# A change to a kernel

A Trainium2 kernel in raw Bass. Each change is traced through the code before it is run; then its result is given, and at the end why.

## The inputs

From the reference program:

~~~python
kernel_name = 'mk_adaln_d1_jaxref_r8_9651f8'
~~~

The reference program's inputs, by name, type and shape:

~~~text
L0_attn_x: float32 [16, 256, 128]
L0_attn_Wq: float32 [128, 128]
L0_attn_bq: float32 [128]
L0_attn_Wk: float32 [128, 128]
L0_attn_bk: float32 [128]
L0_attn_Wv: float32 [128, 128]
L0_attn_bv: float32 [128]
L0_attn_Wo: float32 [128, 128]
L0_attn_bo: float32 [128]
L0_attn_W1: float32 [128, 512]
L0_attn_b1: float32 [512]
L0_attn_W2: float32 [512, 128]
L0_attn_b2: float32 [128]
L0_attn_g1: float32 [128]
L0_attn_beta1: float32 [128]
L0_attn_g2: float32 [128]
L0_attn_beta2: float32 [128]
L0_ffn_W_r: float32 [128, 128]
L0_ffn_W_k: float32 [128, 128]
L0_ffn_W_v: float32 [128, 128]
L0_ffn_mu_r: float32 [128]
L0_ffn_mu_k: float32 [128]
L0_c: float32 [16, 128]
L0_wmod: float32 [128, 768]
~~~

## The kernel

This version passes the check below. Parts that the changes do not touch are left out, as marked.

~~~python
from contextlib import ExitStack
import numpy as np
import concourse.bass as bass
from concourse import mybir
F32 = mybir.dt.float32
BF16 = mybir.dt.bfloat16
ALU = mybir.AluOpType
ACT = mybir.ActivationFunctionType
S, L, D = 16, 256, 128
NC = L // 128
H, DH = 16, 8
FF = 4
# ... lines 13 to 22 stand in the diff
            return ctx.enter_context(nc.sbuf_tensor(name, shape, dt))
        def sem(name):
            return ctx.enter_context(nc.semaphore(name))
        banks = [ctx.enter_context(nc.psum_tensor(f"bank{i}", [128, 512], F32)) for i in range(8)]
        kqvo = sb("kqvo", [128, 4, D])
        wk, wq, wv, wo = (kqvo[:, i, :] for i in range(4))
        w12 = sb("w12", [128, 2, FF * 128])
        w1, w2 = w12[:, 0, :], w12[:, 1, :].rearrange("p (f d) -> p f d", f=FF)
        mix_w = sb("mix_w", [128, 3, D])
        wrT, wkT, wvT = (mix_w[:, i, :] for i in range(3))
        cols = sb("cols", [128, COLS])
        wmod = sb("wmod", [128, 6 * D])
        ident = sb("ident", [128, 128])
        ones = sb("ones", [128, 1])
        headmask = sb("headmask", [128, H, DH])
        power = sb("power", [128, NC])
# ... lines 39 to 41 left out
        b1_cols = sb("b1_cols", [128, FF])
        beta1_b2 = sb("beta1_b2", [128, 1])
# ... lines 44 to 48 left out
        modT = sb("modT", [128, KINDS, S])
# ... lines 50 to 58 left out
        high = [sb(f"high{i}", [3, D], BF16) for i in range(2)]
# ... lines 60 to 67 stand in the diff
        k_sb = sb("k_sb", [128, NC, D])
# ... lines 69 to 74 left out
        ksum = a_sb[:, D:D + 1]
        kv_raw = sb("kv_raw", [128, D])
# ... lines 77 to 81 left out
        ny = sb("ny", [128, NC, D])
        x1T = sb("x1T", [128, L])
        hid = sb("hid", [128, FF, L])
        z1 = sb("z1", [128, NC, D])
        xb = sb("xb", [128, NC, D])
        x2 = [sb(f"x2_{p}", [128, NC, D]) for p in range(2)]
        n3 = sb("n3", [128, NC, D])
        keepT = sb("keepT", [128, 2, L])
        mixT = sb("mixT", [128, 2, L])
# ... lines 91 to 99 stand in the diff
        vare = {n: sb(f"vare_{n}", [128, NC]) for n in NORMS}
        rstd = {n: sb(f"rstd_{n}", [128, NC]) for n in NORMS}
        x_in = [sem(f"x_in{i}") for i in range(3)]
        cols_loaded, kq_loaded = sem("cols_loaded"), sem("kq_loaded")
# ... lines 104 to 112 stand in the diff
        cols_mm, bv_mm, bias_mm, b1_mm = map(sem, ("cols_mm", "bv_mm", "bias_mm", "b1_mm"))
        bq_ok, b1_ok = sem("bq_ok"), sem("b1_ok")
        parts, cols_ok, bv_ok = sem("parts"), sem("cols_ok"), sem("bv_ok")
        gate_ok, shift_cols = sem("gate_ok"), sem("shift_cols")
# ... lines 117 to 119 left out
        (hT_ok, x1T_ok, expk_ok, expq_ok, attT_ok, hida_ok, hidb_ok, keep_ok, a_ok, tanh_ok, reluk_ok, ksq_ok) = map(
            sem, ("hT_ok x1T_ok expk_ok expq_ok attT_ok hida_ok hidb_ok keep_ok a_ok tanh_ok reluk_ok "
                 "ksq_ok").split())
        (n1_ok, ny_ok, n3_ok, k_ok, q_ok, wvm_ok, kvr_ok, den_ok, rden_ok, att_ok, z1_ok, x2_ok, mix_ok,
         prod_ok) = map(sem, ("n1_ok ny_ok n3_ok k_ok q_ok wvm_ok kvr_ok den_ok rden_ok att_ok z1_ok x2_ok mix_ok "
# ... lines 125 to 131 stand in the diff
        x_dram = a["x"].rearrange("s (c p) d -> p (s c) d", p=128)
        out_dram = out.rearrange("s (c p) d -> s p c d", p=128)
# ... lines 134 to 145 stand in the diff
            count = min(count, most)
            if count > 0:
                eng.wait_ge(signal, count)
        block = ctx.enter_context(nc.Block())
        @block.sync
        def _(sp):
            sp.dma_start(x_all[:, 0:NC, :], x_dram[:, 0:NC, :]).then_inc(x_in[0], 16)
            sp.dma_start(wmod[:, 0:2 * D], a["wmod"][:, 0:2 * D]).then_inc(wmod_loaded[0], 16)
            sp.dma_start(kqvo[:, 0:2, :], a["kqvo"][:, 0:2, :]).then_inc(kq_loaded, 16)
            sp.dma_start(kqvo[:, 2:4, :], a["kqvo"][:, 2:4, :]).then_inc(wvo_loaded, 16)
            sp.dma_start(x_all[:, NC:4 * NC, :], x_dram[:, NC:4 * NC, :]).then_inc(x_in[1], 16)
            sp.dma_start(wmod[:, 2 * D:], a["wmod"][:, 2 * D:]).then_inc(wmod_loaded[1], 16)
# ... lines 158 to 199 stand in the diff
            act.wait_ge(const_dve, 2)
            nc.scalar.activation(table_load[:, :], neg1[:, :], ACT.Tanh)
            act.dma_start(bias3[:, :], a["bk"].rearrange("(a d) -> a d", a=1).broadcast_to([3, D])).then_inc(bias_loaded, 16)
            act.wait_ge(cols_loaded, 16)
            nc.scalar.activation(tanh_c[:, :], cols[:, 0:S], ACT.Tanh, scale=0.5).then_inc(tanh_c_ok, 1)
            act.dma_start(mix_w[:, :, :], a["mix_w"]).then_inc(mix_loaded, 16)
# ... lines 206 to 211 stand in the diff
                    need(act, y_mm, sa - 1)
                    need(act, hT_mm, sa + 1)
                    nc.scalar.activation(hT[t % 2][:, :], banks[0][:, 0:L], ACT.Identity, scale=mod_col(CA, sa),
                                         bias=mod_col(SABO, sa)).then_inc(hT_ok, 1)
                if live(t - 2):
                    need(act, x1T_mm, sd + 1)
                    nc.scalar.activation(x1T[:, :], banks[7][:, 0:L], ACT.Identity, scale=cols[:, G1:G1 + 1],
                                         bias=beta1_b2[:, :]).then_inc(x1T_ok, 1)
                if live(t - 4):
                    need(act, mix_ok, sc)
# ... lines 222 to 232 stand in the diff
                    if t == 0:
# ... lines 234 to 260 left out
                if live(t - 4):
# ... lines 262 to 267 left out
                    nc.scalar.activation(tanh_r[:, :, :], chunked(banks[4]), ACT.Tanh, scale=0.5).then_inc(tanh_ok, 1)
                if t == 1:
                    act.wait_ge(gates_turned, 1)
# ... lines 271 to 278 stand in the diff
            nc.gpsimd.memset(headmask[:, :, :], 1.0).then_inc(const_pool, 1)
# ... lines 280 to 289 left out
            def norm_scale(name, count):
                need(pool, mv_ok[name], count)
                nc.gpsimd.tensor_tensor(vare[name][:, :], mv[name][:, :, 1], eps[:, :], ALU.add).then_inc(vare_ok[name], 1)
# ... lines 293 to 308 stand in the diff
                    nc.gpsimd.tensor_tensor(k_pair[:, :], k_sb[:, 0, :], k_sb[:, 1, :], ALU.add).then_inc(pair_ok, 1)
                y_first = t == S
                if y_first:
                    norm_scale("ny", sb_ + 1)
                if live(t - 3):
                    norm_scale("n3", sp_ + 1)
                if live(t):
                    need(pool, a_ok, sa + 1)
                    nc.gpsimd.tensor_tensor(kvs[:, D:D + H], headmask[:, :, 0], ksum.broadcast_to([128, H]),
                                            ALU.mult).then_inc(s16_ok, 1)
                if live(t - 1) and not y_first:
                    norm_scale("ny", sb_ + 1)
                if live(t):
                    need(pool, kvr_ok, sa + 1)
                    nc.gpsimd.tensor_tensor(kvs[:, 0:D], kv_raw[:, :], headmask[:, :, :].rearrange("p h d -> p (h d)"),
# ... lines 324 to 341 stand in the diff
            nc.vector.memset(ones[:, :], 1.0).then_inc(const_dve, 1)
            nc.vector.memset(neg1[:, :], -1.0).then_inc(const_dve, 1)
            nc.vector.memset(ones3[:, :], 0.0).then_inc(const_dve, 1)
            nc.vector.memset(eps[:, :], EPS_LN).then_inc(const_dve, 1)
# ... lines 346 to 349 left out
            def norm_stats(name, source):
                for c in range(NC):
                    ins = nc.vector.bn_stats(stats[name][:, c, :], source(c))
                ins.then_inc(stats_ok[name], 1)
            def norm_mv(name, count=None):
                if count is not None:
                    dve.wait_ge(const_dve, 1)
                    need(dve, stats_ok[name], count)
                for c in range(NC):
                    ins = nc.vector.bn_aggr(mv[name][:, c, :], stats[name][:, c, :])
                ins.then_inc(mv_ok[name], 1)
# ... lines 361 to 419 left out
            def shift_columns():
                dve.wait_ge(cols_ok, 2)
                for i in range(2):
                    mu = cols[:, MU + i:MU + i + 1]
                    nc.vector.tensor_scalar(modT[:, FIRST + i, :], modT[:, SB, :], mu, None, ALU.mult)
                    last = nc.vector.tensor_scalar(modT[:, MOVE + i, :], modT[:, CB, :], mu, None, ALU.mult)
                last.then_inc(shift_cols, 1)
                dve.wait_ge(shift_cols, 1)
                nc.vector.tensor_tensor(modT[:, KEEP:KEEP + 2, :], modT[:, CB:CB + 1, :].broadcast_to([128, 2, S]),
                                        modT[:, MOVE:MOVE + 2, :], ALU.subtract).then_inc(shift_cols, 1)
            def take_n3(t):
# ... lines 431 to 463 stand in the diff
                y = chunked(banks[1])
                z = chunked(banks[6])
                x2_p = x2[(t - 3) % 2]
                step_end(t - 1)
                def q_elu():
# ... lines 469 to 478 stand in the diff
                        last = nc.vector.tensor_tensor(att[:, c, :].rearrange("p (h d) -> p h d", h=H),
                                                       u[:, c, 0:D].rearrange("p (h d) -> p h d", h=H),
                                                       rden[:, c, :].unsqueeze(2).broadcast_to([128, H, DH]), ALU.mult)
                    last.then_inc(att_ok, 1)
# ... lines 483 to 499 left out
                if live(t - 1):
                    need(dve, den_ok, sb_ + 1)
# ... lines 502 to 516 stand in the diff
                    need(dve, expk_ok, sa + 1)
# ... lines 518 to 530 stand in the diff
                    norm_stats("n3", lambda c: x2_p[:, c, :])
                    if y_first:
                        norm_mv("ny", sb_ + 1)
                if t == 1:
# ... lines 535 to 548 stand in the diff
                    next_n1()
# ... lines 550 to 553 left out
                if live(t - 1) and not y_first:
                    norm_mv("ny", sb_ + 1)
                if t == 1:
# ... lines 557 to 569 stand in the diff
                if t == 1:
                    dve.wait_ge(b1_mm, 1)
# ... lines 572 to 578 stand in the diff
            def keep_warm(count):
                for _ in range(count):
                    nc.tensor.matmul(banks[7][:, 0:128], warm[:, :], warm[:, :], start=True, stop=True)
# ... lines 582 to 613 left out
            def transpose_in(bank, tile, signal):
                for c in range(NC):
                    last = nc.tensor.transpose(bank[:, c * 128:(c + 1) * 128], tile[:, c, :], ident[:, :])
                last.then_inc(signal, 1)
# ... lines 618 to 620 left out
            def feed_forward_out(f0, f1):
                for f in range(f0, f1):
                    for c in range(NC):
                        last = nc.tensor.matmul(banks[6][:, c * D:(c + 1) * D], hid[:, f, c * 128:(c + 1) * 128], w2[:, f, :],
                                                start=False, stop=(f == FF - 1 and c == NC - 1))
                return last
            def n3_transposes(t):
                sc = t - 4
                need(pe, n3_ok, sc + 1)
                need(pe, mix_ok, sc)
                transpose_in(banks[2], n3, h2T_mm)
            def mix_products(t):
                sc = t - 4
                if live(t - 4):
                    if sc == 0:
                        pe.wait_ge(mix_loaded, 16)
                    need(pe, attT_ok, sc + 4)
                    need(pe, mixk_ok, sc + 1)
                    nc.tensor.matmul(banks[0][:, 0:L], wkT, mixT[:, 1, :], start=True, stop=True).then_inc(kk_mm, 1)
                    need(pe, mix_ok, sc + 1)
                    need(pe, k_ok, sc + 5)
                    for c in range(NC):
                        last = nc.tensor.matmul(banks[4][:, c * D:(c + 1) * D], mixT[:, 0, c * 128:(c + 1) * 128], wrT,
                                                start=True, stop=True)
                    last.then_inc(r_mm, 1)
            def step(t):
# ... lines 647 to 667 left out
                if live(t - 2):
                    need(pe, ny_ok, sd + 1)
                    need(pe, hida_ok, sd)
                    transpose_in(banks[7], ny, x1T_mm)
# ... lines 672 to 683 stand in the diff
                    need(pe, q_ok, sb_ + 1)
                    need(pe, ny_ok, sb_)
                    for c in range(NC):
                        last = nc.tensor.matmul(banks[1][:, c * (D + H):(c + 1) * (D + H)], qT[:, c * 128:(c + 1) * 128],
# ... lines 688 to 736 left out
                if live(t):
                    need(pe, pair_ok, sa + 1)
                    nc.tensor.matmul(banks[3][:, D:D + 1], k_pair[:, :], ones[:, :], start=True, stop=True).then_inc(aks_mm, 1)
                    if t == 0:
                        keep_warm(2)
                if t == 1:
# ... lines 743 to 749 stand in the diff
                        need(pe, hida_ok, sd + 1)
# ... lines 751 to 754 left out
                if live(t):
                    need(pe, a_ok, sa + 1)
                    need(pe, wvm_ok, sa + 1)
# ... lines 758 to 781 stand in the diff
    nc = bacc.Bacc("TRN2", target_bir_lowering=False, num_devices=1)
    attn = {n: inputs[f"L0_attn_{n}"] for n in ("x", "Wq", "bq", "Wk", "bk", "Wv", "bv", "Wo", "bo", "W1", "b1", "W2", "b2",
# ... lines 784 to 804 left out
    scratch = {"bv": nc.dram_tensor("bv_rows_dram", (S, D), F32, kind="Internal").ap(),
               "rows": nc.dram_tensor("mod_rows_dram", (S, 3, D), F32, kind="Internal").ap()}
# ... lines 807 to 809 left out
~~~

## The check

Each version is built for the chip and then run in the instruction-level simulator with its race detector on. The run must end, and the outputs must be finite and agree with the reference within bounds. A version can fail by a data race, a semaphore race, a deadlock, NaN or inf, wrong values, a read of memory that it has not written, or a refusal by the build. The simulator fills memory that was never written with NaN and refuses most reads of bytes that still belong to an earlier tile.

## Change 1, to the kernel above

~~~diff
--- before.py
+++ after.py
@@ -13,10 +13,14 @@
 EPS_ATTN = 1e-6
 EPS_LN = 1e-5
 WARM = 8
-STEPS_DEEP = 4
+MIX_AT = 8
 G1, BETA1, MU, B1, BQ, B2, G2, BETA2, BO, COLS = (S + i for i in (0, 1, 2, 4, 8, 9, 10, 11, 12, 15))
 CA, CB, SA, SB, MOVE, KEEP, FIRST, SABO, KINDS = 0, 1, 2, 3, 4, 6, 8, 10, 11
 G_ROW, GB_ROW, GATE_ROW = range(3)
+R_W, K_W = range(2)
+BV_PARTS = ((0, 2), (2, 8), (8, 16))
+GM_PARTS = ((0, 2), (2, 6), (6, 11), (11, 16))
+LAST = S - 1
 def build(nc, a, out, scratch):
     with ExitStack() as ctx:
         def sb(name, shape, dt=F32):
@@ -60,8 +64,8 @@
         rest = sb("rest", [3, D])
         bias_parts = sb("bias_parts", [128, D], BF16)
         x_all = sb("x_all", [128, S * NC, D])
-        bv_row = [sb(f"bv_row{p}", [128, D]) for p in range(2)]
-        gm_rows = [sb(f"gm_rows{p}", [128, 3, D]) for p in range(2)]
+        bv_row = sb("bv_row", [128, S, D])
+        gm_rows = sb("gm_rows", [128, S, 3, D])
         n1 = [sb(f"n1_{p}", [128, NC, D]) for p in range(2)]
         hT = [sb(f"hT{p}", [128, L]) for p in range(2)]
         exp_k = sb("exp_k", [128, NC, D])
@@ -91,9 +95,16 @@
         tanh_r = sb("tanh_r", [128, NC, D])
         relu_k = sb("relu_k", [128, L])
         ksqT = sb("ksqT", [128, L])
-        wv_gate = sb("wv_gate", [128, D])
+        wv_gate = [sb(f"wv_gate{p}", [128, D]) for p in range(4)]
         prod = sb("prod", [128, NC, D])
-        out_sb = sb("out_sb", [128, NC, D])
+        out_sb = [sb(f"out_sb{p}", [128, NC, D]) for p in range(2)]
+        xb_last = sb("xb_last", [128, NC, D])
+        mix_now = sb("mix_now", [128, 2, D])
+        mix_prev = sb("mix_prev", [128, 2, D])
+        h2 = [sb(f"h2_{p}", [128, 1 + L]) for p in range(2)]
+        shift_n3 = sb("shift_n3", [128, NC])
+        relu_last, ksq_last = sb("relu_last", [128, L]), sb("ksq_last", [128, L])
+        tanh_last, prod_last, out_last = (sb(n, [128, NC, D]) for n in ("tanh_last", "prod_last", "out_last"))
         NORMS = ("n1", "ny", "z", "n3")
         stats = {n: sb(f"stats_{n}", [128, NC, 6]) for n in NORMS}
         mv = {n: sb(f"mv_{n}", [128, NC, 2]) for n in NORMS}
@@ -104,9 +115,10 @@
         wmod_loaded = [sem(f"wmod_loaded{i}") for i in range(2)]
         wvo_loaded, w12_loaded, mix_loaded = map(sem, ("wvo_loaded", "w12_loaded", "mix_loaded"))
         bv_loaded, bias_loaded, bv_stored, rows_stored = map(sem, ("bv_loaded", "bias_loaded", "bv_stored", "rows_stored"))
-        bv_in = [sem(f"bv_in{p}") for p in range(2)]
-        gm_in = [sem(f"gm_in{p}") for p in range(2)]
-        stored = sem("stored")
+        bv_in = [sem(f"bv_in{i}") for i in range(len(BV_PARTS))]
+        gm_in = [sem(f"gm_in{i}") for i in range(len(GM_PARTS))]
+        stored = [sem(f"stored{p}") for p in range(2)]
+        stored_last = [sem(f"stored_last{c}") for c in range(NC)]
         const_pool, const_dve = sem("const_pool"), sem("const_dve")
         tanh_c_ok, silu_ok = sem("tanh_c_ok"), sem("silu_ok")
         warm_ok, gates_turned, rows_ok = sem("warm_ok"), sem("gates_turned"), sem("rows_ok")
@@ -125,7 +137,12 @@
                               "prod_ok").split())
         stats_ok = {n: sem(f"stats_ok_{n}") for n in NORMS}
         mv_ok = {n: sem(f"mv_ok_{n}") for n in NORMS}
-        mixk_ok, last_ok = sem("mixk_ok"), sem("last_ok")
+        mixk_ok, keepk_ok = sem("mixk_ok"), sem("keepk_ok")
+        hid_last, vare_last, shift_ok, mixw_ok = map(sem, ("hid_last", "vare_last", "shift_ok", "mixw_ok"))
+        x2_last, n3_last, z_last, h2T_last, kk_last, r_last, v_last, h2_ok, relu_last_ok, ksq_last_ok, tanh_last_ok, \
+            prod_last_ok, out_last_ok = ([sem(f"{n}{c}") for c in range(NC)] for n in (
+                "x2_last n3_last z_last h2T_last kk_last r_last v_last h2_ok relu_last_ok ksq_last_ok tanh_last_ok "
+                "prod_last_ok out_last_ok").split())
         s16_ok, kv_ok, xb_ok, wvg_ok, out_ok, pair_ok = map(sem, "s16_ok kv_ok xb_ok wvg_ok out_ok pair_ok".split())
         vare_ok = {n: sem(f"vare_ok_{n}") for n in NORMS}
         rstd_ok = {n: sem(f"rstd_ok_{n}") for n in NORMS}
@@ -134,12 +151,16 @@
         def chunked(bank):
             return bank[:, 0:NC * D].rearrange("p (c d) -> p c d", c=NC)
         def steps(step):
-            for t in range(S + STEPS_DEEP):
+            for t in range(S + 1):
                 step(t)
         def live(s):
             return 0 <= s < S
         def draining(t):
             return t >= S
+        def part_of(parts, s):
+            return next(i for i, (first, end) in enumerate(parts) if first <= s < end)
+        def gate_tile(s):
+            return wv_gate[s % 4]
         def hidden_bank(t):
             return banks[3] if draining(t) else banks[6]
         def need(eng, signal, count, most=S):
@@ -158,42 +179,34 @@
             sp.wait_ge(bv_ok, 1)
             sp.dma_start(scratch["bv"], bv_rows[:, :]).then_inc(bv_stored, 16)
             sp.wait_ge(bv_stored, 16)
-            def load_bv(t):
-                if not live(t):
-                    return
-                s, p = t, t % 2
-                need(sp, kvr_ok, s - 1)
-                sp.dma_start(bv_row[p][:, :], scratch["bv"][s:s + 1, :].broadcast_to([128, D])).then_inc(bv_in[p], 16)
-            def load_gm(t):
-                if not live(t):
-                    return
-                s, p = t, t % 2
-                need(sp, wvg_ok, s - 1)
-                sp.dma_start(gm_rows[p][:, :, :],
-                             scratch["rows"][s:s + 1, :, :].broadcast_to([128, 3, D])).then_inc(gm_in[p], 16)
-            def store(t):
-                if not live(t):
-                    return
-                s = t
-                need(sp, out_ok, s + 1)
-                if s == S - 1:
-                    sp.dma_start(out_dram[s, :, 0, :], out_sb[:, 0, :]).then_inc(stored, 16)
-                else:
-                    sp.dma_start(out_dram[s:s + 1, :, :, :].squeeze(0), out_sb[:, :, :]).then_inc(stored, 16)
+            def load_bv(i):
+                first, end = BV_PARTS[i]
+                sp.dma_start(bv_row[:, first:end, :],
+                             scratch["bv"][first:end, :].unsqueeze(0).broadcast_to([128, end - first, D])).then_inc(bv_in[i], 16)
+            def load_gm(i):
+                first, end = GM_PARTS[i]
+                sp.dma_start(gm_rows[:, first:end, :, :],
+                             scratch["rows"][first:end, :, :].unsqueeze(0).broadcast_to([128, end - first, 3, D])).then_inc(
+                                 gm_in[i], 16)
             load_bv(0)
+            sp.dma_start(w12[:, :, :], a["w12"]).then_inc(w12_loaded, 16)
             load_bv(1)
-            sp.dma_start(w12[:, :, :], a["w12"]).then_inc(w12_loaded, 16)
             sp.dma_start(x_all[:, 4 * NC:, :], x_dram[:, 4 * NC:, :]).then_inc(x_in[2], 16)
+            load_bv(2)
             sp.wait_ge(rows_ok, 1)
             sp.dma_start(scratch["rows"], mod_rows[:, :, :]).then_inc(rows_stored, 16)
             sp.wait_ge(rows_stored, 16)
-            def step(t):
-                if t > 0:
-                    load_bv(t + 1)
-                load_gm(t - 2)
-                store(t - 4)
-            steps(step)
-            sp.wait_ge(stored, 16 * (S + 1))
+            for i in range(len(GM_PARTS)):
+                load_gm(i)
+            for s in range(LAST):
+                sp.wait_ge(out_ok, s + 1)
+                sp.dma_start(out_dram[s, :, :, :], out_sb[s % 2][:, :, :]).then_inc(stored[s % 2], 16)
+            sp.wait_ge(out_last_ok[0], 1)
+            sp.dma_start(out_dram[LAST, :, 0, :], out_last[:, 0, :]).then_inc(stored_last[0], 16)
+            sp.wait_ge(stored[0], 16 * (S // 2))
+            sp.wait_ge(stored[1], 16 * (S // 2 - 1))
+            for c in range(NC):
+                sp.wait_ge(stored_last[c], 16)
         @block.scalar
         def _(act):
             act.dma_start(cols[:, :], a["cols"]).then_inc(cols_loaded, 16)
@@ -206,6 +219,11 @@
             act.wait_ge(cols_ok, 1)
             def mod_col(kind, s):
                 return modT[:, kind, s:s + 1]
+            def keep_first(s):
+                nc.scalar.activation(keepT[:, :, 0:1], modT[:, FIRST:FIRST + 2, s:s + 1], ACT.Copy)
+            def keep(i, s):
+                nc.scalar.activation(keepT[:, i, 1:L], banks[2][:, 0:L - 1], ACT.Identity, scale=mod_col(KEEP + i, s),
+                                     bias=mod_col(SB, s)).then_inc((keep_ok, keepk_ok)[i], 1)
             def step(t):
                 sa, sb_, sd, sc = t, t - 1, t - 2, t - 4
                 if live(t):
@@ -222,11 +240,9 @@
                     need(act, h2T_mm, sc + 1)
                     if sc == 0:
                         act.wait_ge(shift_cols, 2)
-                    nc.scalar.activation(keepT[:, :, 0:1], modT[:, FIRST:FIRST + 2, sc:sc + 1], ACT.Copy)
-                    for i in range(2):
-                        last = nc.scalar.activation(keepT[:, i, 1:L], banks[2][:, 0:L - 1], ACT.Identity,
-                                                    scale=mod_col(KEEP + i, sc), bias=mod_col(SB, sc))
-                    last.then_inc(keep_ok, 1)
+                    keep_first(sc)
+                    keep(K_W, sc)
+                    keep(R_W, sc)
                 if live(t):
                     need(act, k_mm, sa + 1)
                     nc.scalar.activation(exp_k[:, :, :], chunked(banks[4]), ACT.Exp, bias=neg1[:, :]).then_inc(expk_ok, 1)
@@ -271,8 +287,65 @@
                     nc.scalar.activation(mod_rows[:, :, :], banks[2][0:S, D:4 * D].rearrange("p (k d) -> p k d", k=3),
                                          ACT.Copy).then_inc(rows_ok, 1)
             steps(step)
-            act.wait_ge(last_ok, 2)
-            act.dma_start(out_dram[S - 1, :, 1, :], out_sb[:, 1, :]).then_inc(stored, 16)
+            def squared_relu(bank, relu, square, part, relu_signal, signal, count):
+                nc.scalar.activation(relu[:, part], bank[:, part], ACT.Relu).then_inc(relu_signal, 1)
+                act.wait_ge(relu_signal, count)
+                nc.scalar.activation(square[:, part], relu[:, part], ACT.Square).then_inc(signal, 1)
+            s13, s14 = LAST - 2, LAST - 1
+            whole, c0, c1 = slice(0, L), slice(0, 128), slice(128, L)
+            act.wait_ge(mix_ok, s13)
+            keep_first(s13)
+            act.wait_ge(x1T_mm, S)
+            nc.scalar.activation(x1T[:, :], banks[7][:, 0:L], ACT.Identity, scale=cols[:, G1:G1 + 1],
+                                 bias=beta1_b2[:, :]).then_inc(x1T_ok, 1)
+            act.wait_ge(h2T_mm, s13 + 1)
+            keep(K_W, s13)
+            act.wait_ge(w1a_mm, S)
+            for f in range(FF):
+                if f == 2:
+                    act.wait_ge(w1b_mm, S)
+                bank = banks[3] if f >= 2 else banks[7]
+                nc.scalar.activation(hid[:, f, :], bank[:, f % 2 * L:(f % 2 + 1) * L], ACT.Relu,
+                                     bias=b1_cols[:, f:f + 1]).then_inc(hid_last, 1)
+            keep(R_W, s13)
+            act.wait_ge(shift_ok, 1)
+            for c in range(NC):
+                last = nc.scalar.activation(n3[:, c, :], x2[s14 % 2][:, c, :], ACT.Identity, scale=rstd["n3"][:, c:c + 1],
+                                            bias=shift_n3[:, c:c + 1])
+            last.then_inc(n3_ok, 1)
+            act.wait_ge(kk_mm, s13 + 1)
+            squared_relu(banks[0], relu_k, ksqT, whole, reluk_ok, ksq_ok, s13 + 1)
+            act.wait_ge(h2T_mm, s14 + 1)
+            nc.scalar.activation(h2[0][:, 1:1 + L], banks[2][:, 0:L], ACT.Identity, scale=mod_col(CB, s14),
+                                 bias=mod_col(SB, s14)).then_inc(h2_ok[0], 1)
+            act.wait_ge(r_mm, s13 + 1)
+            act.wait_ge(prod_ok, s13)
+            nc.scalar.activation(tanh_r[:, :, :], chunked(banks[4]), ACT.Tanh, scale=0.5).then_inc(tanh_ok, 1)
+            def h2_of_last(c):
+                act.wait_ge(h2T_last[c], 1)
+                nc.scalar.activation(h2[1][:, 1 + c * 128:1 + (c + 1) * 128], banks[(7, 3)[c]][:, 0:128], ACT.Identity,
+                                     scale=mod_col(CB, LAST), bias=mod_col(SB, LAST)).then_inc(h2_ok[1], 1)
+            def squared_relu_of_last(c):
+                act.wait_ge(kk_last[c], 1)
+                squared_relu(banks[(0, 2)[c]], relu_last, ksq_last, (c0, c1)[c], relu_last_ok[c], ksq_last_ok[c], 1)
+            def tanh_of_last(c):
+                act.wait_ge(r_last[c], 1)
+                nc.scalar.activation(tanh_last[:, c, :], banks[(4, 1)[c]][:, c * D:(c + 1) * D], ACT.Tanh,
+                                     scale=0.5).then_inc(tanh_last_ok[c], 1)
+            h2_of_last(0)
+            act.wait_ge(kk_mm, s14 + 1)
+            act.wait_ge(v_mm, s13 + 1)
+            squared_relu(banks[0], relu_k, ksqT, whole, reluk_ok, ksq_ok, s14 + 1)
+            h2_of_last(1)
+            act.wait_ge(r_mm, s14 + 1)
+            act.wait_ge(prod_ok, s14)
+            nc.scalar.activation(tanh_r[:, :, :], chunked(banks[4]), ACT.Tanh, scale=0.5).then_inc(tanh_ok, 1)
+            squared_relu_of_last(0)
+            tanh_of_last(0)
+            squared_relu_of_last(1)
+            tanh_of_last(1)
+            act.wait_ge(out_last_ok[1], 1)
+            act.dma_start(out_dram[LAST, :, 1, :], out_last[:, 1, :]).then_inc(stored_last[1], 16)
         @block.gpsimd
         def _(pool):
             nc.gpsimd.memset(ident[:, :], 0.0).then_inc(const_pool, 1)
@@ -293,16 +366,31 @@
                 need(pool, vare_ok[name], count)
                 nc.gpsimd.tensor_tensor(rstd[name][:, :], vare[name][:, :], power[:, :], ALU.pow).then_inc(rstd_ok[name], 1)
             norm_scale("n1", 1)
+            def gate_weights(s):
+                need(pool, v_mm, s - 3)
+                pool.wait_ge(gm_in[part_of(GM_PARTS, s)], 16)
+                nc.gpsimd.tensor_tensor(gate_tile(s)[:, :], wvT, gm_rows[:, s, GATE_ROW, :], ALU.mult).then_inc(wvg_ok, 1)
+            def x_plus_shift(s, tile):
+                pool.wait_ge(gm_in[part_of(GM_PARTS, s)], 16)
+                nc.gpsimd.tensor_tensor(tile[:, :, :], x_all[:, NC * s:NC * (s + 1), :],
+                                        gm_rows[:, s, GB_ROW:GB_ROW + 1, :].broadcast_to([128, NC, D]),
+                                        ALU.add).then_inc(xb_ok, 1)
+            def take_out(s):
+                need(pool, stored[s % 2], 16 * (s // 2), 16 * S)
+                need(pool, prod_ok, s + 1)
+                nc.gpsimd.tensor_tensor(out_sb[s % 2][:, :, :], x2[s % 2][:, :, :], prod[:, :, :], ALU.add).then_inc(out_ok, 1)
             def step(t):
                 sa, sb_, sd, sp_, sc = t, t - 1, t - 2, t - 3, t - 4
                 if live(t + 1):
                     norm_scale("n1", sa + 2)
                 if live(t - 4):
-                    need(pool, v_mm, sc)
                     if sc == 0:
                         pool.wait_ge(mix_loaded, 16)
-                    nc.gpsimd.tensor_tensor(wv_gate[:, :], wvT, gm_rows[t % 2][:, GATE_ROW, :],
-                                            ALU.mult).then_inc(wvg_ok, 1)
+                    gate_weights(sc)
+                if t == S:
+                    x_plus_shift(LAST, xb_last)
+                    for s in range(LAST - 2, S):
+                        gate_weights(s)
                 if live(t):
                     need(pool, aks_mm, sa)
                     need(pool, k_ok, sa + 1)
@@ -324,18 +412,35 @@
                                             ALU.mult).then_inc(kv_ok, 1)
                 if live(t - 2):
                     need(pool, x2_ok, sd)
-                    need(pool, gm_in[t % 2], 16 * (sd // 2 + 1), 16 * S)
-                    nc.gpsimd.tensor_tensor(xb[:, :, :], x_all[:, NC * sd:NC * (sd + 1), :],
-                                            gm_rows[t % 2][:, GB_ROW:GB_ROW + 1, :].broadcast_to([128, NC, D]),
-                                            ALU.add).then_inc(xb_ok, 1)
-                    norm_scale("z", sd + 1)
+                    x_plus_shift(sd, xb)
+                    if t < S:
+                        norm_scale("z", sd + 1)
+                    else:
+                        tail_scale("z", slice(0, NC), 1)
                 if live(t - 4):
-                    need(pool, stored, 16 * sc, 16 * S)
-                    need(pool, prod_ok, sc + 1)
-                    part = slice(0, 1) if sc == S - 1 else slice(0, NC)
-                    nc.gpsimd.tensor_tensor(out_sb[:, part, :], x2[t % 2][:, part, :], prod[:, part, :],
-                                            ALU.add).then_inc(out_ok, 1)
+                    take_out(sc)
+                if t == MIX_AT:
+                    nc.gpsimd.tensor_tensor(mix_now[:, :, :], mix_w[:, 0:2, :],
+                                            cols[:, MU:MU + 2].unsqueeze(2).broadcast_to([128, 2, D]),
+                                            ALU.mult).then_inc(mixw_ok, 1)
+                    pool.wait_ge(mixw_ok, 1)
+                    nc.gpsimd.tensor_tensor(mix_prev[:, :, :], mix_w[:, 0:2, :], mix_now[:, :, :],
+                                            ALU.subtract).then_inc(mixw_ok, 1)
+                    for i in range(2):
+                        nc.gpsimd.memset(h2[i][:, 0:1], 0.0).then_inc(mixw_ok, 1)
+            def tail_scale(name, part, count):
+                pool.wait_ge(vare_last, count)
+                nc.gpsimd.tensor_tensor(rstd[name][:, part], vare[name][:, part], power[:, part],
+                                        ALU.pow).then_inc(rstd_ok[name], 1)
             steps(step)
+            first, second = slice(0, 1), slice(1, 2)
+            tail_scale("n3", slice(0, NC), 2)
+            tail_scale("z", first, 3)
+            tail_scale("z", second, 4)
+            tail_scale("n3", first, 5)
+            tail_scale("n3", second, 6)
+            take_out(LAST - 2)
+            take_out(LAST - 1)
         @block.vector
         def _(dve):
             nc.vector.memset(warm[:, :], 1.0).then_inc(warm_ok, 1)
@@ -431,33 +536,43 @@
                 sp_ = t - 3
                 need(dve, h2T_mm, sp_)
                 normalise("n3", n3, lambda c: x2[(t - 3) % 2][:, c, :], sp_ + 1, n3_ok)
+            def centred(s):
+                z = chunked(banks[6])
+                need(dve, mv_ok["z"], s + 1)
+                dve.wait_ge(gm_in[part_of(GM_PARTS, s)], 16)
+                for c in range(NC):
+                    last = nc.vector.scalar_tensor_tensor(z1[:, c, :], z[:, c, :], mv["z"][:, c, 0:1],
+                                                          gm_rows[:, s, G_ROW, :], ALU.subtract, ALU.mult)
+                last.then_inc(z1_ok, 1)
+            def middle(s):
+                need(dve, xb_ok, s + 1)
+                need(dve, out_ok, s - 1)
+                need(dve, z1_ok, s + 1)
+                need(dve, rstd_ok["z"], s + 1)
+                for c in range(NC):
+                    last = nc.vector.scalar_tensor_tensor(x2[s % 2][:, c, :], z1[:, c, :], rstd["z"][:, c:c + 1],
+                                                          xb[:, c, :], ALU.mult, ALU.add)
+                last.then_inc(x2_ok, 1)
             def step_end(t):
                 sd, sc = t - 2, t - 4
                 z = chunked(banks[6])
                 if live(t - 2):
                     need(dve, z_mm, sd + 1)
                     norm_stats("z", lambda c: z[:, c, :])
-                z_first = t == S + 1
-                if z_first:
+                if live(t - 4):
+                    gated(sc)
+                if live(t - 2):
                     norm_mv("z", sd + 1)
-                    take_n3(t)
-                if live(t - 4):
-                    need(dve, tanh_ok, sc + 1)
-                    need(dve, v_mm, sc + 1)
-                    if sc == S - 1:
-                        dve.wait_ge(out_ok, S - 1)
-                        dve.wait_ge(stored, 16 * (S - 1))
-                        for c, signal in enumerate((prod_ok, last_ok)):
-                            nc.vector.scalar_tensor_tensor(prod[:, c, :], tanh_r[:, c, :], 1.0, banks[5][:, c * D:(c + 1) * D],
-                                                           ALU.add, ALU.mult).then_inc(signal, 1)
-                        dve.wait_ge(last_ok, 1)
-                        nc.vector.tensor_tensor(out_sb[:, 1, :], x2[(S - 1) % 2][:, 1, :], prod[:, 1, :],
-                                                ALU.add).then_inc(last_ok, 1)
-                    else:
-                        nc.vector.scalar_tensor_tensor(prod[:, :, :], tanh_r[:, :, :], 1.0, chunked(banks[5]), ALU.add,
-                                                       ALU.mult).then_inc(prod_ok, 1)
-                if live(t - 2) and not z_first:
-                    norm_mv("z", sd + 1)
+            def gated(s):
+                need(dve, tanh_ok, s + 1)
+                need(dve, v_mm, s + 1)
+                need(dve, out_ok, s)
+                nc.vector.scalar_tensor_tensor(prod[:, :, :], tanh_r[:, :, :], 1.0, chunked(banks[5]), ALU.add,
+                                               ALU.mult).then_inc(prod_ok, 1)
+            def mix_half(i, s):
+                need(dve, (keep_ok, keepk_ok)[i], s + 1)
+                nc.vector.scalar_tensor_tensor(mixT[:, i, :], banks[2][:, 0:L], modT[:, MOVE + i, s:s + 1],
+                                               keepT[:, i, :], ALU.mult, ALU.add).then_inc((mix_ok, mixk_ok)[i], 1)
             def step(t):
                 sa, sb_, sd, sp_, sc = t, t - 1, t - 2, t - 3, t - 4
                 u = banks[1][:, 0:NC * (D + H)].rearrange("p (c e) -> p c e", c=NC)
@@ -469,10 +584,6 @@
                     need(dve, expq_ok, sa + 1)
                     nc.vector.scalar_tensor_tensor(qT[:, :], exp_q[:, :], 1.0, relu_q[:, :], ALU.min,
                                                    ALU.add).then_inc(q_ok, 1)
-                def mix(i):
-                    need(dve, keep_ok, sc + 1)
-                    nc.vector.scalar_tensor_tensor(mixT[:, i, :], banks[2][:, 0:L], modT[:, MOVE + i, sc:sc + 1],
-                                                   keepT[:, i, :], ALU.mult, ALU.add).then_inc((mix_ok, mixk_ok)[i], 1)
                 def attention():
                     need(dve, rden_ok, sb_ + 1)
                     for c in range(NC):
@@ -502,15 +613,11 @@
                     nc.vector.reciprocal(rden[:, :, :], den[:, :, :]).then_inc(rden_ok, 1)
                 if t == S:
                     attention()
-                if draining(t) and t != S + 2:
-                    mix(1)
-                    mix(0)
+                if draining(t):
+                    mix_half(K_W, sc)
+                    mix_half(R_W, sc)
                 if live(t - 3):
-                    need(dve, rstd_ok["z"], sp_ + 1)
-                    for c in range(NC):
-                        last = nc.vector.scalar_tensor_tensor(z1[:, c, :], z[:, c, :], mv["z"][:, c, 0:1],
-                                                              gm_rows[(t - 3) % 2][:, G_ROW, :], ALU.subtract, ALU.mult)
-                    last.then_inc(z1_ok, 1)
+                    centred(sp_)
                 if live(t - 1) and not draining(t):
                     attention()
                 if live(t):
@@ -518,13 +625,7 @@
                     nc.vector.scalar_tensor_tensor(k_sb[:, :, :], exp_k[:, :, :], 1.0, chunked(banks[4]), ALU.min,
                                                    ALU.max).then_inc(k_ok, 1)
                 if live(t - 3):
-                    need(dve, xb_ok, sp_ + 1)
-                    need(dve, out_ok, sp_ - 1)
-                    need(dve, z1_ok, sp_ + 1)
-                    for c in range(NC):
-                        last = nc.vector.scalar_tensor_tensor(x2_p[:, c, :], z1[:, c, :], rstd["z"][:, c:c + 1],
-                                                              xb[:, c, :], ALU.mult, ALU.add)
-                    last.then_inc(x2_ok, 1)
+                    middle(sp_)
                     if y_first:
                         y_stats()
                     need(dve, x2_ok, sp_ + 1)
@@ -535,14 +636,10 @@
                     second_columns()
                     gate_columns()
                 if live(t - 4) and not draining(t):
-                    mix(1)
-                    mix(0)
-                if t == S + 2:
-                    mix(1)
+                    mix_half(K_W, sc)
+                    mix_half(R_W, sc)
                 if live(t - 3):
                     norm_mv("n3", sp_ + 1)
-                if t == S + 2:
-                    mix(0)
                 if t < 3:
                     q_elu()
                 if live(t + 1) and not (t == 1):
@@ -557,13 +654,15 @@
                     next_n1()
                 if y_first:
                     normalise("ny", ny, lambda c: y[:, c, :], sb_ + 1, ny_ok)
-                if live(t - 3) and not (t == S + 1):
+                if t == S:
+                    gated(sc)
+                if live(t - 3):
                     take_n3(t)
                 if live(t):
                     need(dve, a_ok, sa + 1)
-                    need(dve, bv_in[t % 2], 16 * (sa // 2 + 1), 16 * S)
+                    need(dve, bv_in[part_of(BV_PARTS, sa)], 16, 16)
                     need(dve, kv_mm, sa + 1)
-                    nc.vector.scalar_tensor_tensor(kv_raw[:, :], bv_row[t % 2][:, :], ksum, banks[3][:, 0:D],
+                    nc.vector.scalar_tensor_tensor(kv_raw[:, :], bv_row[:, sa, :], ksum, banks[3][:, 0:D],
                                                    ALU.mult, ALU.add).then_inc(kvr_ok, 1)
                 if live(t - 1) and not y_first:
                     normalise("ny", ny, lambda c: y[:, c, :], sb_ + 1, ny_ok)
@@ -572,7 +671,85 @@
                     nc.vector.tensor_tensor(b1_cols[:, :], cols[:, B1:B1 + FF], banks[6][:, 0:FF], ALU.subtract).then_inc(b1_ok, 1)
                     shift_columns()
             steps(step)
-            step_end(S + STEPS_DEEP - 1)
+            s13, s14 = LAST - 2, LAST - 1
+            def stats_of(name, source, c):
+                nc.vector.bn_stats(stats[name][:, c, :], source).then_inc(stats_ok[name], 1)
+            def mv_of(name, c, count):
+                dve.wait_ge(stats_ok[name], count)
+                nc.vector.bn_aggr(mv[name][:, c, :], stats[name][:, c, :]).then_inc(mv_ok[name], 1)
+            def vare_of(name, part, count):
+                dve.wait_ge(mv_ok[name], count)
+                nc.vector.tensor_scalar(vare[name][:, part], mv[name][:, part, 1], EPS_LN, None, ALU.add).then_inc(vare_last, 1)
+            def z_of_last(c):
+                return banks[(6, 1)[c]][:, c * D:(c + 1) * D]
+            def z_norm_of_last(c):
+                dve.wait_ge(z_last[c], 1)
+                stats_of("z", z_of_last(c), c)
+                mv_of("z", c, S + c)
+                vare_of("z", slice(c, c + 1), S + c)
+            def centred_last(c):
+                nc.vector.scalar_tensor_tensor(z1[:, c, :], z_of_last(c), mv["z"][:, c, 0:1], gm_rows[:, LAST, G_ROW, :],
+                                               ALU.subtract, ALU.mult).then_inc(z1_ok, 1)
+            def middle_last(c):
+                dve.wait_ge(xb_ok, S)
+                dve.wait_ge(out_ok, s13)
+                dve.wait_ge(z1_ok, S + c)
+                dve.wait_ge(rstd_ok["z"], S + c)
+                nc.vector.scalar_tensor_tensor(x2[LAST % 2][:, c, :], z1[:, c, :], rstd["z"][:, c:c + 1], xb_last[:, c, :],
+                                               ALU.mult, ALU.add).then_inc(x2_last[c], 1)
+            def n3_norm_of_last(c):
+                dve.wait_ge(x2_last[c], 1)
+                stats_of("n3", x2[LAST % 2][:, c, :], c)
+                mv_of("n3", c, S + c)
+                vare_of("n3", slice(c, c + 1), S + c)
+            def n3_of_last(c):
+                dve.wait_ge(h2T_mm, S - 1)
+                dve.wait_ge(rstd_ok["n3"], S + c)
+                nc.vector.tensor_scalar(n3[:, c, :], x2[LAST % 2][:, c, :], mv["n3"][:, c, 0:1], rstd["n3"][:, c:c + 1],
+                                        ALU.subtract, ALU.mult).then_inc(n3_last[c], 1)
+            def gated_last(c):
+                dve.wait_ge(tanh_last_ok[c], 1)
+                dve.wait_ge(v_last[c], 1)
+                nc.vector.scalar_tensor_tensor(prod_last[:, c, :], tanh_last[:, c, :], 1.0,
+                                               banks[(5, 6)[c]][:, c * D:(c + 1) * D], ALU.add,
+                                               ALU.mult).then_inc(prod_last_ok[c], 1)
+            def out_of_last(c):
+                dve.wait_ge(prod_last_ok[c], 1)
+                nc.vector.tensor_tensor(out_last[:, c, :], x2[LAST % 2][:, c, :], prod_last[:, c, :],
+                                        ALU.add).then_inc(out_last_ok[c], 1)
+            z = chunked(banks[6])
+            dve.wait_ge(z_mm, LAST)
+            norm_stats("z", lambda c: z[:, c, :])
+            norm_mv("z", LAST)
+            vare_of("z", slice(0, NC), LAST)
+            centred(s14)
+            mix_half(K_W, s13)
+            middle(s14)
+            dve.wait_ge(x2_ok, LAST)
+            norm_stats("n3", lambda c: x2[s14 % 2][:, c, :])
+            norm_mv("n3", LAST)
+            vare_of("n3", slice(0, NC), LAST)
+            z_norm_of_last(0)
+            mix_half(R_W, s13)
+            dve.wait_ge(rstd_ok["n3"], LAST)
+            nc.vector.scalar_tensor_tensor(shift_n3[:, :], mv["n3"][:, :, 0], -1.0, rstd["n3"][:, :], ALU.mult,
+                                           ALU.mult).then_inc(shift_ok, 1)
+            centred_last(0)
+            z_norm_of_last(1)
+            middle_last(0)
+            dve.wait_ge(n3_ok, LAST)
+            n3_norm_of_last(0)
+            centred_last(1)
+            middle_last(1)
+            n3_norm_of_last(1)
+            n3_of_last(0)
+            gated(s13)
+            n3_of_last(1)
+            gated(s14)
+            gated_last(0)
+            out_of_last(0)
+            gated_last(1)
+            out_of_last(1)
         @block.tensor
         def _(pe):
             pe.wait_ge(warm_ok, 1)
@@ -672,12 +849,7 @@
                 if live(t - 4):
                     if sc == 0:
                         pe.wait_ge(rows_ok, 1)
-                    if t == S + 2:
-                        keep_warm(2)
-                    if not (t == S + 3):
-                        n3_transposes(t)
-                    if t >= S + 2:
-                        keep_warm(5)
+                    n3_transposes(t)
                 if live(t - 1):
                     need(pe, s16_ok, sb_ + 1)
                     need(pe, kv_ok, sb_ + 1)
@@ -743,7 +915,6 @@
                     hidden_bias()
                     turn_gates()
                 mix_products(t)
-                z_first = t == S + 1
                 if live(t - 2):
                     if draining(t):
                         need(pe, z1_ok, sd)
@@ -758,24 +929,108 @@
                     nc.tensor.matmul(banks[3][:, 0:D], a_sb[:, 0:D], wv_mod[:, :], start=True, stop=True).then_inc(kv_mm, 1)
                 if live(t - 2):
                     feed_forward_out(0, 2)
-                if z_first:
-                    need(pe, hidb_ok, sd + 1)
-                    feed_forward_out(2, FF).then_inc(z_mm, 1)
-                if t == S + 2:
-                    n3_transposes(t + 1)
                 if live(t - 4):
                     need(pe, ksq_ok, sc + 1)
                     need(pe, wvg_ok, sc + 1)
                     need(pe, q_ok, sc + 5)
+                    need(pe, prod_ok, sc)
                     for c in range(NC):
-                        last = nc.tensor.matmul(banks[5][:, c * D:(c + 1) * D], ksqT[:, c * 128:(c + 1) * 128], wv_gate[:, :],
+                        last = nc.tensor.matmul(banks[5][:, c * D:(c + 1) * D], ksqT[:, c * 128:(c + 1) * 128], gate_tile(sc)[:, :],
                                                 start=True, stop=True)
                     last.then_inc(v_mm, 1)
-                if live(t - 2) and not z_first:
+                if live(t - 2):
                     if draining(t):
                         need(pe, hidb_ok, sd + 1)
                     feed_forward_out(2, FF).then_inc(z_mm, 1)
             steps(step)
+            s13, s14 = LAST - 2, LAST - 1
+            def tokens(c):
+                return slice(c * 128, (c + 1) * 128)
+            pe.wait_ge(ny_ok, S)
+            pe.wait_ge(hida_ok, LAST)
+            transpose_in(banks[7], ny, x1T_mm)
+            n3_transposes(s13 + 4)
+            pe.wait_ge(x1T_ok, S)
+            pe.wait_ge(hidb_ok, LAST)
+            for f in range(FF):
+                bank = banks[3] if f >= 2 else banks[7]
+                last = nc.tensor.matmul(bank[:, f % 2 * L:(f % 2 + 1) * L], w1[:, f * 128:(f + 1) * 128], x1T[:, :],
+                                        start=True, stop=True)
+                if f % 2 == 1:
+                    last.then_inc((w1a_mm, w1b_mm)[f // 2], 1)
+            pe.wait_ge(z1_ok, LAST)
+            for c in range(NC):
+                dest = banks[(6, 1)[c]][:, c * D:(c + 1) * D]
+                nc.tensor.matmul(dest, x1T[:, tokens(c)], ident[:, :], start=True, stop=False, is_transpose=True)
+                for f in range(FF):
+                    if c == 0:
+                        pe.wait_ge(hid_last, f + 1)
+                    last = nc.tensor.matmul(dest, hid[:, f, tokens(c)], w2[:, f, :], start=False, stop=(f == FF - 1))
+                last.then_inc(z_last[c], 1)
+            def value_product(s):
+                pe.wait_ge(ksq_ok, s + 1)
+                pe.wait_ge(wvg_ok, s + 1)
+                pe.wait_ge(prod_ok, s)
+                for c in range(NC):
+                    last = nc.tensor.matmul(banks[5][:, c * D:(c + 1) * D], ksqT[:, tokens(c)], gate_tile(s)[:, :],
+                                            start=True, stop=True)
+                last.then_inc(v_mm, 1)
+            def key_product(bank, tile, first, count):
+                nc.tensor.matmul(bank[:, first:first + count], mix_now[:, K_W, :], tile[:, 1 + first:1 + first + count],
+                                 start=True, stop=False)
+                return nc.tensor.matmul(bank[:, first:first + count], mix_prev[:, K_W, :], tile[:, first:first + count],
+                                        start=False, stop=True)
+            def receptance_product(bank, tile, c):
+                nc.tensor.matmul(bank[:, c * D:(c + 1) * D], tile[:, 1 + c * 128:1 + (c + 1) * 128], mix_now[:, R_W, :],
+                                 start=True, stop=False)
+                return nc.tensor.matmul(bank[:, c * D:(c + 1) * D], tile[:, tokens(c)], mix_prev[:, R_W, :], start=False,
+                                        stop=True)
+            def transpose_last(c):
+                pe.wait_ge(n3_last[c], 1)
+                pe.wait_ge(hid_last, FF)
+                nc.tensor.transpose(banks[(7, 3)[c]][:, 0:128], n3[:, c, :], ident[:, :]).then_inc(h2T_last[c], 1)
+            def key_last(c):
+                pe.wait_ge(h2_ok[1], c + 1)
+                if c == 0:
+                    pe.wait_ge(reluk_ok, LAST)
+                else:
+                    pe.wait_ge(h2_ok[0], 1)
+                key_product(banks[(0, 2)[c]], h2[1], c * 128, 128).then_inc(kk_last[c], 1)
+            def receptance_last(c):
+                if c == 0:
+                    pe.wait_ge(tanh_ok, LAST)
+                else:
+                    pe.wait_ge(z1_ok, S + 1)
+                receptance_product(banks[(4, 1)[c]], h2[1], c).then_inc(r_last[c], 1)
+            def value_last(c):
+                pe.wait_ge(ksq_last_ok[c], 1)
+                pe.wait_ge(wvg_ok, S)
+                if c == 0:
+                    pe.wait_ge(prod_ok, LAST)
+                nc.tensor.matmul(banks[(5, 6)[c]][:, c * D:(c + 1) * D], ksq_last[:, tokens(c)], gate_tile(LAST)[:, :],
+                                 start=True, stop=True).then_inc(v_last[c], 1)
+            mix_products(s13 + 4)
+            pe.wait_ge(n3_ok, LAST)
+            pe.wait_ge(mix_ok, s13 + 1)
+            transpose_in(banks[2], n3, h2T_mm)
+            value_product(s13)
+            pe.wait_ge(h2_ok[0], 1)
+            pe.wait_ge(mixw_ok, 4)
+            pe.wait_ge(reluk_ok, s13 + 1)
+            key_product(banks[0], h2[0], 0, L).then_inc(kk_mm, 1)
+            transpose_last(0)
+            pe.wait_ge(tanh_ok, s13 + 1)
+            for c in range(NC):
+                last = receptance_product(banks[4], h2[0], c)
+            last.then_inc(r_mm, 1)
+            transpose_last(1)
+            key_last(0)
+            value_product(s14)
+            key_last(1)
+            receptance_last(0)
+            value_last(0)
+            receptance_last(1)
+            value_last(1)
 def kernel(**inputs):
     import concourse.bacc as bacc
     from concourse.bass_utils import run_bass_kernel_spmd
~~~

### Trace

1. Hunks in order.
- Constants: `MIX_AT`, `R_W, K_W`, `BV_PARTS`, `GM_PARTS`, `LAST = 15`.
- Buffers: `bv_row` and `gm_rows` hold all 16 samples; `wv_gate` gets 4 tiles and `out_sb` 2; new tiles `xb_last`, `mix_now`, `mix_prev`, `h2`, `shift_n3`, `*_last`. `x2` is not in the diff.
- Semaphores: loads per part, `stored` per parity, per-half `*_last` lists, `vare_last`.
- `steps` now runs t = 0..16 instead of 0..19.
- SP: bulk loads, a plain store loop for samples 0..14, and half of sample 15.
- ACT: `keep` split by half, plus a written-out tail.
- Pool: `gate_weights`, `x_plus_shift`, `take_out`, `tail_scale`, plus a tail.
- DVE: `centred`, `middle`, `gated`, `mix_half`, plus a tail.
- PE: tail for samples 13, 14 and 15 on banks 0 to 7.

2. Stores and loads. `stored[0]` takes samples 0,2,..,14: 8 x 16 = 128 = `16 * (S // 2)`. `stored[1]` takes 1,..,13: 7 x 16 = 112 = `16 * (S // 2 - 1)`. `take_out(12)` needs `stored[0]` at 96, which is samples 0..10, the earlier users of `out_sb[0]`. The Trainium skill, in its DMA page, says that only the full 16 of a DMA means its data landed and warns against two DMAs in flight on one semaphore. Here each part has its own semaphore, and `stored` is per parity. For `take_out(2)` the wait is 16, and store 2 cannot be issued before `take_out(2)` itself, so no later store can fill the count. Closed.

3. `wv_gate`. `gate_weights(s)` writes tile s % 4 after `v_mm` >= s - 3, that is, after sample s-4 was consumed. At t = 16 it runs for 12, 13, 14 and 15; the largest count is 12, reached by PE at t = 15. That settles the tiles.

4. `xb_ok`. At t = 16 `x_plus_shift(LAST, xb_last)` raises it from 14 to 15, before the write of `xb` for sample 14 raises it to 16. `middle(14)` needs only 15. Can it read `xb` too early? It also has `need(dve, rstd_ok["z"], s + 1)` = 15, and that increment is `tail_scale("z", slice(0, NC), 1)`, issued on Pool after the `xb` write. Each Q7 core works its share of instructions in order, so completion of the later one on all eight cores covers the earlier. The second wait closes it.

5. `vare_last`. DVE raises it for z(14), n3(14), z half 0, z half 1, n3 half 0, n3 half 1: 1..6. Pool waits 1, then 2..6 with the same names in the same order. `rstd_ok["z"]` reads 14 after the samples 0..13, then 15, 16, 17; `middle_last(c)` wants 16 + c. `z1_ok` reads 14, then 15 by `centred(14)`, 16 and 17 by `centred_last`; `z1_ok` waits match. `rstd_ok["n3"]` behaves alike. Counts agree.

6. Slots of `x2`. The unchanged line is `x2 = [sb(f"x2_{p}", [128, NC, D]) for p in range(2)]`, so sample s uses tile s % 2. Sample 13 is in tile 1, sample 14 in tile 0, sample 15 in tile 1 again. Who is the last reader of sample 13's tile? `take_out(13)`: `out_sb[1] = x2[1] + prod`.

`middle(s)` guards with `need(dve, out_ok, s - 1)`: for s = 14 it wants 13, which is `take_out(0..12)`, so sample 12 has left tile 0. For s = 15 the same rule would want 14, which is `take_out(13)` done.

`middle_last` has `dve.wait_ge(out_ok, s13)` with s13 = `LAST - 2` = 13. That count is met by `take_out(12)` at Pool's t = 16. It then writes `x2[LAST % 2][:, c, :]`, tile 1.

7. Does something else put `take_out(13)` ahead? Pool's tail reads:
`tail_scale("n3", first, 5)`, `tail_scale("n3", second, 6)`, `take_out(LAST - 2)`, `take_out(LAST - 1)`.
`vare_last` = 5 comes from `n3_norm_of_last(0)`, which waits `x2_last[0]`, raised by `middle_last(0)`. `vare_last` = 6 likewise follows `middle_last(1)`. So Pool cannot reach `take_out(13)` before both halves of tile 1 hold sample 15. Also `take_out(13)` needs `prod_ok` >= 14, raised by `gated(s13)`, which stands on DVE after both `middle_last` calls. The order is therefore fixed: sample 15 is written first, then read as if it were sample 13.

The result is `out_sb[1] = x2(15) + prod(13)`, and SP stores it to `out_dram[13]`. Every access is ordered by semaphores, so no race is reported here; the value is finite and belongs to a different sample. `take_out(14)` reads tile 0, untouched by sample 15, and `out_of_last` reads tile 1 rightly.

8. Could anything fail before the comparison? Deadlock: DVE `gated(13)` needs `tanh_ok` 14 and `v_mm` 14. PE's `value_product(13)` needs `ksq_ok` 14 from ACT, which needs `kk_mm` 14 from `mix_products(17)`; that needs `mixk_ok` 14, reached before `middle(14)`. PE's w2 loop waits `hid_last`, ACT's loop waits `w1a_mm`, and `z1_ok` 15 comes from `centred(14)`, which depends on none of the tail's PE work. `gated(14)` needs `out_ok` 14 from `take_out(13)`, which waits only on `gated(13)` and earlier. `h2_of_last(1)` needs `n3_of_last(1)`, placed after `gated(13)` and before `gated(14)`. The chain ends.

9. Banks. z half 1 goes to bank 1 after `ny_ok` 16, the last reader of y. Half transposes into banks 7 and 3 follow `hid_last` 4. Key half 1 in bank 2 follows `h2_ok[0]`; receptance half 1 in bank 1 follows `z1_ok` 17; value half 1 in bank 6 follows the same wait. Bank 4 waits `tanh_ok` 15, bank 0 `reluk_ok` 15, bank 5 `prod_ok` 15. No two engines are left on one bank unordered.

10. `h2[1]`. ACT writes columns 129..256 while `key_last(0)` may read 0..128; these are disjoint. Column 0 is zeroed by Pool at t = 8, and PE waits `mixw_ok` 4. `n3` for sample 14 is written by ACT after `h2T_mm` 14, so the transposes of 13 are past.

11. Added SBUF is about 30 KiB for `bv_row` and `gm_rows` and some 15 KiB of tail tiles, against 208 KiB usable; the total cannot be formed from the printed lines.

12. Weighing: the one fault found is step 7, certain on every schedule, ordered and finite. The run should end cleanly, with sample 13 of the output built on sample 15's `x2`. The forecast is a mismatch against the reference.

Verdict before the run: it gives wrong values (chance of passing: 4 in 100).

### Result

The version failed with a data race.

~~~text
PsumBankConflict: PSUM bank conflict (core 0): DVE READ(bank2) and the earlier Activation READ(bank2) both use PSUM bank 2, partitions 0-31, and nothing orders them: the earlier instruction is Activation instruction #263 and engine DVE is only synchronized with Activation instructions through #262.
Prior Instruction I-634 : ACT Activation out=[dt.float32@keepT_set+1:[[512, 128], [1, 255]]] in=[dt.float32@bank2_set:[[512, 128], [1, 255]], dt.float32@modT_set+60:[[176, 128], [1, 1]], dt.float32@modT_set+108:[[176, 128], [1, 1]], 0] func=ActivationFunctionType.Identity  update:S[keep_ok]++1
Current Instruction I-2276 : DVE TensorScalarPtr wait:S[keepk_ok]>=13 out=[dt.float32@mixT_set+256:[[512, 128], [1, 256]]] in=[dt.float32@bank2_set:[[512, 128], [1, 256]], dt.float32@modT_set+92:[[176, 128], [1, 1]], dt.float32@keepT_set+256:[[512, 128], [1, 256]]] op0=AluOpType.mult reverse0=False op1=AluOpType.add reverse1=False apply_transpose=False is_tensor_scalar_addr=False is_scalar_tensor_tensor=True is_tensor_tensor_scan=False negate_second_output=False  update:S[mixk_ok]++1
~~~

## Trying a fix

Activation #263 raises `keep_ok`, so it is `keep(R_W, 12)`. DVE waits `keepk_ok` >= 13 and runs `mix_half(K_W, 12)` at t = 16. Splitting `keep` lets both engines read bank 2 at once. The draining branch lacks the `expk_ok` wait that precedes the mix in earlier steps, so DVE needs `keep_ok` 13 there. The tail has the same slip: nothing orders `keep(R_W, s13)` against `mix_half(K_W, s13)`. Making ACT wait for `mixk_ok` 14 leaves DVE's early K half in place; making DVE wait for `keep_ok` would hold it behind the hidden activations. Step 7's separate overwrite also holds: `middle_last` replaces sample 13 in `x2[1]` before `take_out(13)`. Waiting for `out_ok` 14 would deadlock, because `gated(s13)` comes later on DVE, so sample 15 needs a third tile.

~~~diff
--- before.py
+++ after.py
@@ -89,5 +89,5 @@
         z1 = sb("z1", [128, NC, D])
         xb = sb("xb", [128, NC, D])
-        x2 = [sb(f"x2_{p}", [128, NC, D]) for p in range(2)]
+        x2 = [sb(f"x2_{p}", [128, NC, D]) for p in range(3)]
         n3 = sb("n3", [128, NC, D])
         keepT = sb("keepT", [128, 2, L])
@@ -308,4 +308,5 @@
                 nc.scalar.activation(hid[:, f, :], bank[:, f % 2 * L:(f % 2 + 1) * L], ACT.Relu,
                                      bias=b1_cols[:, f:f + 1]).then_inc(hid_last, 1)
+            act.wait_ge(mixk_ok, s13 + 1)
             keep(R_W, s13)
             act.wait_ge(shift_ok, 1)
@@ -615,4 +616,5 @@
                     attention()
                 if draining(t):
+                    need(dve, keep_ok, sc + 1)
                     mix_half(K_W, sc)
                     mix_half(R_W, sc)
@@ -696,9 +698,9 @@
                 dve.wait_ge(z1_ok, S + c)
                 dve.wait_ge(rstd_ok["z"], S + c)
-                nc.vector.scalar_tensor_tensor(x2[LAST % 2][:, c, :], z1[:, c, :], rstd["z"][:, c:c + 1], xb_last[:, c, :],
+                nc.vector.scalar_tensor_tensor(x2[2][:, c, :], z1[:, c, :], rstd["z"][:, c:c + 1], xb_last[:, c, :],
                                                ALU.mult, ALU.add).then_inc(x2_last[c], 1)
             def n3_norm_of_last(c):
                 dve.wait_ge(x2_last[c], 1)
-                stats_of("n3", x2[LAST % 2][:, c, :], c)
+                stats_of("n3", x2[2][:, c, :], c)
                 mv_of("n3", c, S + c)
                 vare_of("n3", slice(c, c + 1), S + c)
@@ -706,5 +708,5 @@
                 dve.wait_ge(h2T_mm, S - 1)
                 dve.wait_ge(rstd_ok["n3"], S + c)
-                nc.vector.tensor_scalar(n3[:, c, :], x2[LAST % 2][:, c, :], mv["n3"][:, c, 0:1], rstd["n3"][:, c:c + 1],
+                nc.vector.tensor_scalar(n3[:, c, :], x2[2][:, c, :], mv["n3"][:, c, 0:1], rstd["n3"][:, c:c + 1],
                                         ALU.subtract, ALU.mult).then_inc(n3_last[c], 1)
             def gated_last(c):
@@ -716,5 +718,5 @@
             def out_of_last(c):
                 dve.wait_ge(prod_last_ok[c], 1)
-                nc.vector.tensor_tensor(out_last[:, c, :], x2[LAST % 2][:, c, :], prod_last[:, c, :],
+                nc.vector.tensor_tensor(out_last[:, c, :], x2[2][:, c, :], prod_last[:, c, :],
                                         ALU.add).then_inc(out_last_ok[c], 1)
             z = chunked(banks[6])
~~~

Both bank 2 pairs become ordered, and sample 15 no longer shares a tile with sample 13. The new ACT wait needs only DVE work that follows `keepk_ok` 14, already raised, so no cycle arises. At t = 16 `keep_ok` 13 needs nothing from the DVE instructions behind the wait. The third tile adds 1 KiB per partition, which should fit. The remaining risk is another unordered bank pair that the first stop hid, perhaps in lines left out. Chance of passing: 80 in 100.

The patched version passed the check.

The pass confirms that the whole patch meets the check, not on a chip; no hunk ran alone. It orders the bank 2 readers and gives sample 15 its own tile. The R keep and the K mix lose an overlap that the bank forbids. `middle_last` keeps a needless `dve.wait_ge(out_ok, s13)`, a count for which `middle(s14)` has already waited. The forecast's "needs only DVE work that follows `keepk_ok` 14" is false: `mix_half(K_W, s13)` also follows `dve.wait_ge(z_mm, LAST)`. PE raises that count at t = 16, before its tail, so the new ACT wait still closes no cycle.

## Why change 1 failed

The deciding rule is that two engines may not use one PSUM bank and quadrant at once, even when both only read. It comes from the message and agrees with the PSUM page of the Trainium skill, where such ScalarE and VectorE reads raise an error and mostly return wrong data. The version can go wrong on a chip too if the two overlap (not run). The passing kernel's `last.then_inc(keep_ok, 1)` stood on the second activation, and both mixes waited on it.

For the overwrite the rule is that a tile may be rewritten only after its last reader, and a semaphore order that runs the other way makes wrong values without a race.

The trace in hindsight. Step 9 went wrong with "No two engines are left on one bank unordered". It listed the new PE destinations and never paired ACT's `keep` with DVE's `mix_half`, both readers of `banks[2][:, ...]`. Step 1 noted "`keep` split by half" and no later step took it up. Putting `keep(K_W, sc)`, `keep(R_W, sc)` beside `need(dve, (keep_ok, keepk_ok)[i], s + 1)` shows that the K signal fires one activation early. Step 8 used `mixk_ok` 14 for liveness only.

Step 7's overwrite of `x2[1]` holds on the printed lines, but no run shows it alone; the patched version removes it with a third tile. Step 12's "the one fault found" and its clean run to the end were wrong, since the race is met first.

Step 11 counted loosely. `bv_row` and `gm_rows` grow by 7 + 21 = 28 KiB per partition, and the other new tiles take about 12.5 KiB, not 15.

To carry over. When one completion signal for two reads of a PSUM bank is split into one per read, check that the other engine's first access waits for the read issued last, or that this read waits for that access, above all in drain steps where an unrelated wait no longer covers it.
